# A change to a kernel

A Trainium2 kernel in raw Bass. Each change is traced through the code before it is run; then its result is given, and at the end why.

## The inputs

From the reference program:

~~~python
kernel_name = 'mk_gnn_resnorm_d4_gnn_r32_69cb88'
~~~

The reference program's inputs, by name, type and shape:

~~~text
x: float32 [3125, 128]
src: int32 [103125]
dst: int32 [103125]
edge_weight: float32 [103125]
L0_gnn_weight: float32 [128, 128]
L0_gnn_b: float32 [128]
L1_gnn_W: float32 [128, 128]
L1_gnn_att_src: float32 [4, 32]
L1_gnn_att_dst: float32 [4, 32]
L1_gnn_gat_bias: float32 [128]
L1_gnn_skip_W: float32 [128, 128]
L1_gnn_skip_b: float32 [128]
L1_gnn_ln_g: float32 [128]
L1_gnn_ln_b: float32 [128]
L2_gnn_Wq: float32 [128, 128]
L2_gnn_Wk: float32 [128, 128]
L2_gnn_Wv: float32 [128, 128]
L2_gnn_Wo: float32 [128, 128]
L3_gnn_w1_l: float32 [128, 256]
L3_gnn_w1_r: float32 [128, 256]
L3_gnn_b1: float32 [256]
L3_gnn_w2_l: float32 [256, 128]
L3_gnn_w2_r: float32 [256, 128]
L3_gnn_b2: float32 [128]
~~~

## The kernel

This version passes the check below. Parts that the changes do not touch are left out, as marked.

~~~python
from contextlib import ExitStack
import concourse.bass as bass
from concourse import mybir
F32 = mybir.dt.float32
BF16 = mybir.dt.bfloat16
I32 = mybir.dt.int32
I16 = mybir.dt.int16
ALU = mybir.AluOpType
ACT = mybir.ActivationFunctionType
AX_X = mybir.AxisListType.X
P = 128
N = 3125
D = 128
E = 103125
NT = -(-N // P)
NP = NT * P
REST = N - (NT - 1) * P
BANK = 512
CW = 400
NCW = NP // CW
# ... lines 21 to 23 left out
HEADS = 4
PAIR = 64
C = D // HEADS
# ... lines 27 to 48 left out
EXACT = 256
EPS_LN = 1e-5
# ... lines 51 to 59 left out
        self.L0_gnn_weight = ins["L0_gnn_weight"]
        self.L0_gnn_b = ins["L0_gnn_b"]
        self.L1_gnn_W = ins["L1_gnn_W"]
        self.L1_gnn_att_src = ins["L1_gnn_att_src"]
        self.L1_gnn_att_dst = ins["L1_gnn_att_dst"]
        self.L1_gnn_gat_bias = ins["L1_gnn_gat_bias"]
        self.L1_gnn_skip_W = ins["L1_gnn_skip_W"]
        self.L1_gnn_skip_b = ins["L1_gnn_skip_b"]
        self.L1_gnn_ln_g = ins["L1_gnn_ln_g"]
        self.L1_gnn_ln_b = ins["L1_gnn_ln_b"]
        self.L2_gnn_Wq = ins["L2_gnn_Wq"]
        self.L2_gnn_Wk = ins["L2_gnn_Wk"]
        self.L2_gnn_Wv = ins["L2_gnn_Wv"]
        self.L2_gnn_Wo = ins["L2_gnn_Wo"]
# ... lines 74 to 79 left out
class NormBuffers:
    def __init__(self, sb, layer):
        self.s6 = sb(f"{layer}_ln_s6", [P, NT, 6])
        self.mean = sb(f"{layer}_ln_mean", [P, NT])
        self.dif = sb(f"{layer}_ln_dif", [P, NT])
        self.var = sb(f"{layer}_ln_var", [P, NT])
        self.root = sb(f"{layer}_ln_root", [P, NT])
def edge_tables(nc, k):
    with ExitStack() as ctx:
        def sb(name, shape, dt=F32):
            return ctx.enter_context(nc.sbuf_tensor(name, shape, dt))
        def sem(name):
            return ctx.enter_context(nc.semaphore(name))
# ... lines 93 to 96 left out
        pair = sb("pair", [P, ECT, P, 2])
# ... lines 98 to 118 left out
        own = sb("own", [P, WT, 2 * P])
# ... lines 120 to 126 left out
        end = sb("end", [P, WT])
        crowd = sb("crowd", [P, WT])
        first = sb("first", [P, WT])
        more = sb("more", [P, WT])
        past = sb("past", [P, WT])
        before = sb("before", [P, WT])
        nought = sb("nought", [P, 2 * (NP - ROWS) * NP // P])
        ps = ctx.enter_context(nc.psum_tensor("ps_tab", [P, 8, BANK], F32))
# ... lines 135 to 142 left out
        block = ctx.enter_context(nc.Block())
# ... lines 144 to 220 left out
            def step(ins):
                count[0] += 1
                ins.then_inc(dve_done, 1)
                dve.wait_ge(dve_done, count[0])
# ... lines 225 to 368 left out
        def sb(name, shape, dt=F32):
            return ctx.enter_context(nc.sbuf_tensor(name, shape, dt))
        def sem(name):
            return ctx.enter_context(nc.semaphore(name))
# ... lines 373 to 376 left out
        ps = ctx.enter_context(nc.psum_tensor("bm_ps", [P, 8, BANK], F32))
        used, lows, made, copied, redo_step, redo_made, redo_used, redo_copied, redo_stored = map(
            sem, ("bm_used", "bm_lows", "bm_made", "bm_copied", "bm_redo_step", "bm_redo_made", "bm_redo_used",
                  "bm_redo_copied", "bm_redo_stored"))
        stored = [[sem(f"bm_stored{s}{h}") for h in range(2)] for s in range(2)]
        block = ctx.enter_context(nc.Block())
        WHY = "the tables' ranges lie inside the columns"
        BANKS = 4
        PER_BANK = LW // BANKS
        HALF_BANKS = BANKS // 2
        HALF_LW = LW // 2
        WIDE = 2 * SL
# ... lines 389 to 518 left out
def tile_columns(t, width=D, per_bank=4):
    return t // per_bank, (t % per_bank) * width
def flat(ps, columns=NP):
    return ps[:, :, :].rearrange("p b c -> p (b c)")[:, 0:columns]
def tiles_of(ps):
    return flat(ps).rearrange("p (t d) -> p t d", d=D)
def project(pe, ps, left, weights):
    for t in range(NT):
        b, c = tile_columns(t)
        for n, (lt, w) in enumerate(zip(left, weights)):
            last = pe.matmul(ps[:, b, c:c + D], lt[:, t * P:(t + 1) * P], w, start=n == 0, stop=True,
                             skip_group_check=n > 0)
    return last
def turn(pe, ps, nodes, ident):
    for t in range(NT):
        b, c = tile_columns(t)
        last = pe.transpose(ps[:, b, c:c + P], nodes[:, t, :], ident)
    return last
# ... lines 537 to 539 left out
        last = pe.transpose(ps[:, b, c:c + P], feats[:, t * P:(t + 1) * P], ident)
# ... lines 541 to 544 left out
class Chain:
    def __init__(self, eng, sem):
        self.eng, self.sem, self.n = eng, sem, 0
    def step(self, ins):
        self.n += 1
        ins.then_inc(self.sem, 1)
        self.eng.wait_ge(self.sem, self.n)
def normalise(dve, ch, b, src, dst, var_ready, root_ready, n):
    for t in range(NT):
        last = dve.bn_stats(b.s6[:, t, :], src[:, t, :])
# ... lines 555 to 571 left out
def normalise_rest(act, b, src, dst, var_ready, root_ready, n):
    act.wait_ge(var_ready, 2 * n - 1)
    act.activation(b.root[:], b.var[:], ACT.Sqrt).then_inc(root_ready, 1)
    act.wait_ge(var_ready, 2 * n)
    for t in range(SPLIT, NT):
        last = act.activation(dst[:, t], src[:, t], ACT.Identity, scale=b.root[:, t:t + 1], bias=b.mean[:, t:t + 1])
    last.then_inc(root_ready, 1)
# ... lines 579 to 581 left out
    rows = matrix.rearrange("(t p) c -> t p c", p=P)
# ... lines 583 to 593 left out
        def sem(what):
            return ctx.enter_context(nc.semaphore(f"{name}_{what}"))
# ... lines 596 to 599 left out
        ps = ctx.enter_context(nc.psum_tensor(f"{name}_ps", [P, 8, BANK], F32))
        loaded = [sem(f"loaded{u}") for u in range(UN)]
# ... lines 602 to 605 left out
        block = ctx.enter_context(nc.Block())
# ... lines 607 to 613 left out
        def _(sp):
            load_tiles(sp, k.count_sr, ring, used, loaded)
            if load_inv:
                sp.dma_start(inv_deg[:], k.inv_deg_d.partition_broadcast(P)).then_inc(inv_in, 16)
# ... lines 618 to 674 left out
def gcn_gat_rows(nc, k, heads, cols, e, count):
    with ExitStack() as ctx:
        def sb(name, shape, dt=F32):
            return ctx.enter_context(nc.sbuf_tensor(name, shape, dt))
        def sem(name):
            return ctx.enter_context(nc.semaphore(name))
        TWO = 2
        WIDE = TWO * P
        SUPERS = -(-NT // TWO)
        LAST = SUPERS - 1
        RINGS = 6
        BLOCKS = 2
        PIECES = -(-NT // BLOCKS)
        CUT = RINGS * BLOCKS
        ROWS = PAIR + C + 1
        FLOOR = -1.0e29
        WIDTH = D + 3 * HEADS
        GROUPS = ((0, 12), (12, 20), (20, 25))
        PLACES = (((0, 0, 3), (1, 3, 3), (2, 6, 3), (7, 9, 3)), ((0, 12, 3), (1, 15, 3), (2, 18, 2)),
                  ((4, 20, 3), (5, 23, 2)))
        PER_BANK = BANK // P
# ... lines 696 to 698 left out
        src_rows = sb("gr_src_rows", [P, HEADS, NP])
        count_t = sb("gr_count_t", [P, NT, WIDE])
# ... lines 701 to 703 left out
        XT = e_flat[:, 0:NP]
        HT = e_flat[:, NP:2 * NP]
        agg = r[:, 0, :]
        T = r[:, 1, :].rearrange("p (t d) -> p t d", d=D)
        left = e_flat[:, 0:UN * D].rearrange("p (u d) -> p u d", d=D)
        att = e_flat[:, UN * D:(UN + 2) * D].rearrange("p (s h c) -> p s h c", s=2, c=C)
        mixed = e_flat[:, (UN + 2) * D:(UN + 4) * D].rearrange("p (s h c) -> p s h c", s=2, c=C)
        ring = [src_rows[:, u, :] for u in range(HEADS)] + [
            count_t[:].rearrange("p t c -> p (t c)")[:, 0:NP]]
        gcn_w = sb("gr_gcn_w", [D, D])
        gcn_bias = sb("gr_gcn_bias", [D, 1])
        mixing = sb("gr_mixing", [D, WIDTH])
        watt = sb("gr_watt", [P, 2 * HEADS])
        eps = sb("gr_eps", [P, 1])
        norm = NormBuffers(sb, "gcn")
# ... lines 719 to 722 left out
        lift_u = sb("gr_lift_u", [P, HEADS, TWO])
        out_t = sb("gr_out_t", [P, P])
        node = sb("gr_node", [P, TWO, TWO * (C + 1)])
        ps = ctx.enter_context(nc.psum_tensor("gr_ps", [P, 8, BANK], F32))
# ... lines 727 to 733 left out
        loaded = [sem(f"gr_loaded{j}") for j in range(TWO)]
# ... lines 735 to 741 left out
        nodes_in, next_in = sem("gr_nodes_in"), sem("gr_next_in")
        block = ctx.enter_context(nc.Block())
        counts_out = k.count_sr.rearrange("(b p) c -> p b c", p=P)
        both = k.ident[0:ROWS, :].rearrange("p (q c) -> p q c", c=PAIR)[:, :, 0:C + 1]
        def need(eng, what, value):
            if not isinstance(value, int) or value > 0:
                eng.wait_ge(what, value)
        def is_super(g, which):
# ... lines 750 to 755 stand in the diff
            work(0)
            with eng.Fori(1, LAST - 1) as g:
                work(g)
            work(LAST - 1)
            work(LAST)
# ... lines 761 to 767 left out
        def _(sp):
# ... lines 769 to 775 left out
            def super_tile(g):
# ... lines 777 to 789 left out
                w = width(g) * P
                sp.dma_start(counts_out[:, :, bass.ds(g * WIDE, w)], count_t[:, :, 0:w]).then_inc(stored, 16)
# ... lines 792 to 812 stand in the diff
            sp.wait_ge(stored, SUPERS * 16)
# ... lines 814 to 824 left out
            def super_tile(g):
                for j in range(width(g)):
                    pool.wait_ge(loaded[j], g * 16 + 16)
                    own = count[:, j, bass.ds((g * TWO + j) * P, P)]
                    pool.tensor_tensor(own, own, k.ident[:], ALU.add).then_inc(looped, 1)
# ... lines 830 to 838 left out
        def _(pe):
# ... lines 840 to 860 left out
            def turn_x(n):
                pe.wait_ge(x_ready, n + 1)
                for t in range(*GROUPS[n]):
                    b, c = tile_columns(t)
                    last = pe.transpose(ps[:, b, c:c + P], k.X[:, t, :], k.ident[:])
                last.then_inc(x_turned, 1)
# ... lines 867 to 873 left out
            def turn_piece(g, h, i):
                u = g * HEADS + h
                if i == 0:
                    pe.wait_ge(ranged, u + 1)
                    need(pe, raised, u * PIECES)
                    if h == 0:
                        pe.wait_ge(taken_n, g * 5 + width(g))
                    if h == 1:
# ... lines 882 to 891 stand in the diff
                for j in range(width(g)):
# ... lines 893 to 905 left out
            def other_counts(g):
                pe.wait_ge(raised, g * (HEADS * PIECES) + PIECES)
                turn_counts(g, 1)
            def last_counts(g):
                pe.wait_ge(taken_n, g * 5 + (width(g) + 1))
# ... lines 911 to 917 stand in the diff
                u = g * HEADS + h
                pe.wait_ge(weighed, u * 2 + 1)
                need(pe, drained, u)
# ... lines 921 to 1007 left out
        def _(act):
            def mask(g, j):
                act.wait_ge(looped, g * TWO + (j + 1))
                need(act, bests, g * (2 * HEADS) - (1 - j))
# ... lines 1012 to 1021 stand in the diff
                    need(act, stored, g * 16)
                    need(act, weighed, g * (2 * HEADS) - 1)
# ... lines 1024 to 1072 left out
            def deviate(n):
                tiles = slice(*GROUPS[n])
                act.wait_ge(var_ready, n + 1)
                act.activation(norm.root[:, tiles], norm.var[:, tiles], ACT.Sqrt, scale=1.0 / D, bias=eps[:]
                               ).then_inc(root_ready, 1)
# ... lines 1078 to 1081 left out
            def take_heads(n):
                act.wait_ge(headed, n + 1)
                for b, first, tiles in PLACES[n]:
                    own = slice(first, first + tiles)
                    mixed = ps[:, b, 0:tiles * WIDTH].rearrange("p (s w) -> p s w", w=WIDTH)
                    act.activation(heads[:, :, own, 0:C].rearrange("p h s c -> p s h c"),
# ... lines 1088 to 1093 stand in the diff
                           ).then_inc(spread, 1)
            act.activation(out_t[:, 0:1], eps[:], ACT.Sqrt)
# ... lines 1096 to 1098 left out
            for b in range(NCW):
                act.wait_ge(layered, b + 1)
                act.activation(HT[:, b * CW:(b + 1) * CW], ps[:, b, 0:CW], ACT.Relu, bias=gcn_bias[:]).then_inc(rectified, 1)
            deviate(0)
            mask(0, 0)
# ... lines 1104 to 1115 stand in the diff
                for half in range(2):
                    keep_rows(h, half)
            act.activation(out_t[:, 0:1], eps[:], ACT.Exp)
            act.wait_ge(opened, 1)
            act.wait_ge(heads_out, len(GROUPS))
# ... lines 1121 to 1125 left out
        def _(dve):
# ... lines 1127 to 1168 left out
            def level(g, pair):
# ... lines 1170 to 1178 left out
                dve.wait_ge(bests, g * (2 * HEADS) + (TWO * w * pair + TWO * w))
                dve.tensor_tensor(top, best_u[:, :, 0:w], a_d8, ALU.add).then_inc(small, 1)
                dve.wait_ge(small, done + 1)
                dve.scalar_tensor_tensor(top, top, 0.2, top, ALU.mult, ALU.max).then_inc(small, 1)
                dve.wait_ge(small, done + 2)
# ... lines 1184 to 1213 stand in the diff
                    if h:
                        weigh_rest(g, h - 1)
# ... lines 1216 to 1251 left out
            best(0, 0, 0)
            best(0, 0, 1)
# ... lines 1254 to 1267 stand in the diff
        def sem(name):
            return ctx.enter_context(nc.semaphore(name))
        RING = 4
        PIECES = ((4, 0, 4), (5, 4, 4), (6, 8, 4), (4, 12, 4), (5, 16, 4), (6, 20, 4), (4, 24, 1))
        NPIECE = len(PIECES)
        FREE_AT = (0, 0, 0, 1, 2, 3, 4)
# ... lines 1274 to 1295 stand in the diff
        x_b = pair[:, 0].rearrange("p (t d) -> p t d", d=D)
        node = pair[:, 1, 0:HEADS * FULL_NODES].rearrange("p (h t c) -> p h t c", h=HEADS, c=C + 1)
        ps = ctx.enter_context(nc.psum_tensor("ar_ps", [P, 8, BANK], F32))
        loaded = [sem(f"ar_loaded{u}") for u in range(RING)]
        (big_set, left_ready, masked, scored, bounds, bounded, raised, weighed, turned, taken, summed, kept,
         held) = map(sem, ("ar_big_set", "ar_left_ready", "ar_masked", "ar_scored", "ar_bounds", "ar_bounded",
                           "ar_raised", "ar_weighed", "ar_turned", "ar_taken", "ar_summed", "ar_kept", "ar_held"))
        (w_turned, w_out, joined, joint_out, old_turned, old_out, projected, chain, nodes_used, x_b_used, var_ready,
         root_ready, mean_ready, centred, x_ready, x_turned, xt_out, query_made, query_out) = map(
# ... lines 1305 to 1310 stand in the diff
                for u in range(RING):
                    step(lap * RING + u, u, lap)
# ... lines 1313 to 1317 left out
        def _(sp):
# ... lines 1319 to 1329 left out
                    sp.wait_ge(weighed, t * 2 + (2 * RING + 2))
                    load(t + RING, u)
# ... lines 1332 to 1341 stand in the diff
            for t in range(RING):
                pool.wait_ge(query_out, min(NCW, -(-(t + 1) * P // CW)))
                copy(t, t, 0)
            pool.wait_ge(query_out, NCW)
            each_tile_of(pool, copy, 1)
        @block.tensor
        def _(pe):
# ... lines 1349 to 1361 left out
            def turn_x(n):
                pe.wait_ge(x_ready, n + 1)
                for t in range(*GROUPS[n]):
                    b, c = tile_columns(t)
                    last = pe.transpose(ps[:, b, c:c + P], k.X[:, t, :], k.ident[:])
                last.then_inc(x_turned, 1)
# ... lines 1368 to 1375 stand in the diff
                for b in range(HB):
                    cols = slice(s * HALF + b * CW, s * HALF + (b + 1) * CW)
                    last = pe.matmul(ps[:, b, 0:CW], left[:, u % RING, :], k.XT[:, cols], start=True, stop=True)
                last.then_inc(scored, 1)
            def turn_piece(t, u, i):
# ... lines 1381 to 1387 left out
                last.then_inc(turned, 1)
            def gather(t, i):
                bank, first, n = PIECES[i]
                pe.wait_ge(taken, t * NPIECE + (NPIECE + i + 1))
# ... lines 1392 to 1398 stand in the diff
            def step(t, u, lap):
                for i in range(3):
# ... lines 1401 to 1407 left out
                if exists(t, 2):
                    score(t + 2, u + 2, 0)
# ... lines 1410 to 1422 stand in the diff
            turn_x(0)
# ... lines 1424 to 1437 stand in the diff
            def mask(t, u, lap):
                act.wait_ge(loaded[u], lap * 16 + 16)
                if not isinstance(t, int) or t > 1:
                    act.wait_ge(bounds, t * 2 + 1)
                act.activation(closed[:, u % 2], counts[u], ACT.Relu, scale=-BIG, bias=big[:]).then_inc(masked, 1)
# ... lines 1443 to 1451 left out
            def step(t, u, lap):
                for i in range(3):
                    take(t, i)
                if exists(t, 2):
                    mask(t + 2, (u + 2) % RING, lap + (u + 2) // RING)
                if exists(t, 1):
# ... lines 1458 to 1471 stand in the diff
                for t in range(*GROUPS[n]):
                    last = act.activation(dst[:, t], T[:, t], ACT.Identity, scale=norm.root[:, t:t + 1],
                                          bias=norm.mean[:, t:t + 1])
                last.then_inc(ready, 1)
            def take_queries(n):
# ... lines 1477 to 1490 stand in the diff
                normalise_tiles(0, n, T, centred)
# ... lines 1492 to 1508 stand in the diff
            dve.sem_inc(weighed, 2 * RING)
            dve.sem_inc(kept, 1)
            steps = Chain(dve, chain)
# ... lines 1512 to 1527 left out
            def measure_norm(n):
                first, end = GROUPS[n]
                own = slice(first, end)
# ... lines 1531 to 1536 stand in the diff
                steps.step(dve.scalar_tensor_tensor(norm.dif[:, own], norm.dif[:, own], D / 4.0, norm.dif[:, own], ALU.mult,
                                                    ALU.mult))
                dve.tensor_tensor(norm.var[:, own], norm.var[:, own], norm.dif[:, own], ALU.add).then_inc(var_ready, 1)
# ... lines 1540 to 1574 left out
            def weigh(t, u, s):
                dve.wait_ge(raised, t * 2 + (s + 1))
                half = slice(s * HALF, (s + 1) * HALF)
                dve.tensor_tensor_reduce(out=p[:, u % 2, half], in0=p[:, u % 2, half], in1=counts[u % RING][:, half],
                                         scale=1.0, scalar=0.0, op0=ALU.mult, op1=ALU.add,
# ... lines 1580 to 1588 stand in the diff
                if exists(t, 1):
                    lowest(t + 1, u + 1, 1)
# ... lines 1591 to 1615 left out
            finish_norm(1)
            measure_norm(2)
# ... lines 1618 to 1703 stand in the diff
            return ctx.enter_context(nc.sbuf_tensor(name, shape, dt))
        def sem(name):
            return ctx.enter_context(nc.semaphore(name))
# ... lines 1707 to 1713 left out
        ps = ctx.enter_context(nc.psum_tensor("sh_ps", [P, 8, BANK], F32))
        loaded, made, hid, y_made, y_out, own_made = map(
            sem, ("sh_loaded", "sh_made", "sh_hid", "sh_y_made", "sh_y_out", "sh_own_made"))
        block = ctx.enter_context(nc.Block())
# ... lines 1718 to 1747 left out
        def _(dve):
            dve.wait_ge(y_made, 1)
            dve.tensor_copy(Y[:], tiles_of(ps)).then_inc(y_out, 1)
# ... lines 1751 to 1759 left out
def finish_sage(nc, k, agg, own_t):
    with ExitStack() as ctx:
        def sb(name, shape, dt=F32):
            return ctx.enter_context(nc.sbuf_tensor(name, shape, dt))
        def sem(name):
            return ctx.enter_context(nc.semaphore(name))
        T = sb("fs_t", [P, NT, D])
        b = NormBuffers(sb, "sage")
        ps = ctx.enter_context(nc.psum_tensor("fs_ps", [P, 8, BANK], F32))
        chain, z_ready, gated, turned, var_ready, root_ready, x_ready, stored = map(
            sem, ("fs_chain", "fs_z", "fs_gated", "fs_turned", "fs_var", "fs_root", "fs_x", "fs_stored"))
        block = ctx.enter_context(nc.Block())
# ... lines 1772 to 1780 left out
        def _(act):
            act.wait_ge(z_ready, 1)
            act.activation(agg[:], agg[:], ACT.Sigmoid).then_inc(gated, 1)
            normalise_rest(act, b, T, T, var_ready, root_ready, 1)
        @block.tensor
        def _(pe):
            pe.wait_ge(gated, 1)
            turn_back(pe, ps, agg, k.ident[:]).then_inc(turned, 1)
        @block.sync
        def _(sp):
            sp.wait_ge(x_ready, 1)
            sp.dma_start(k.out[0:(NT - 1) * P, :].rearrange("(t p) d -> p t d", p=P), T[:, 0:NT - 1, :]
                         ).then_inc(stored, 16)
            sp.dma_start(k.out[(NT - 1) * P:N, :], T[0:REST, NT - 1, :]).then_inc(stored, 16)
            sp.wait_ge(stored, 32)
# ... lines 1796 to 1800 left out
        def _(pool):
            pool.sem_clear(range(min(free), max(free) + 1))
def program(nc, ins, out):
    k = Kernel(ins, out)
    def dram(name, shape, dt=F32):
        return nc.dram_tensor(name, shape, dt, kind="Internal").ap()
# ... lines 1807 to 1815 left out
    k.inv_deg_d = dram("inv_deg_d", (NP,))
    with ExitStack() as ctx:
        def sb(name, shape, dt=F32):
            return ctx.enter_context(nc.sbuf_tensor(name, shape, dt))
        k.X = sb("X", [P, NT, D])
        k.ident = sb("ident", [P, P])
        k.zeros = sb("zeros", [P, CW], BF16)
        with ExitStack() as edges:
            def esb(name, shape, dt=F32):
                return edges.enter_context(nc.sbuf_tensor(name, shape, dt))
# ... lines 1826 to 1838 left out
        deg = sb("deg", [P, NT])
# ... lines 1840 to 1846 stand in the diff
              nc.sbuf_tensor("att_cols", [P, 3 * HEADS, NT], F32) as cols,
              nc.sbuf_tensor("exponentials", [P, NT, 2 * P], F32) as e):
# ... lines 1849 to 1857 stand in the diff
            mean_over_edges(nc, k, "sage1", k.X, agg, inv_deg, load_inv=True)
# ... lines 1859 to 1880 left out
~~~

## The check

Each version is built for the chip and then run in the instruction-level simulator with its race detector on. The run must end, and the outputs must be finite and agree with the reference within bounds. A version can fail by a data race, a semaphore race, a deadlock, NaN or inf, wrong values, a read of memory that it has not written, or a refusal by the build. The simulator fills memory that was never written with NaN and refuses most reads of bytes that still belong to an earlier tile.

## Change 1, to the kernel above

~~~diff
--- before.py
+++ after.py
@@ -750,6 +750,13 @@
             return isinstance(g, int) and g == which
         def width(g):
             return 1 if is_super(g, LAST) else TWO
+        def slot(g, h):
+            return h % TWO if is_super(g, LAST) else 0
+        def places(g, h):
+            first = slot(g, h) * P
+            return slice(first, first + (REST if is_super(g, LAST) else WIDE))
+        def rows(g):
+            return REST if is_super(g, LAST) else P
         def columns(g):
             return NP if is_super(g, LAST) else N
         def each_super(eng, work):
@@ -792,21 +799,10 @@
                 if not is_super(g, LAST):
                     for h in range(HEADS - 1):
                         store_node(g, h)
-            sp.dma_start(gcn_w[:], k.L0_gnn_weight).then_inc(weights_in, 16)
-            sp.dma_start(gcn_bias[:], k.L0_gnn_b.rearrange("(p a) -> p a", a=1)).then_inc(weights_in, 16)
-            sp.dma_start(mixing[:, 0:D], k.L1_gnn_W).then_inc(weights_in, 16)
-            for s, a in ((0, k.L1_gnn_att_src), (1, k.L1_gnn_att_dst)):
-                sp.dma_start(att[:, s].rearrange("p h c -> p (h c)"), a.rearrange("h c -> (h c)").partition_broadcast(P)
-                             ).then_inc(weights_in, 16)
             with sp.Fori(0, NT // UN) as lap:
                 for u in range(UN):
                     sp.wait_ge(gcn_used, lap * UN + (u + 1))
                     load_rows(sp, ring[u], k.weight_rs, lap * UN + u).then_inc(gcn_in[u], 16)
-            sp.dma_start(k.skip_w[:], k.L1_gnn_skip_W).then_inc(next_in, 16)
-            for n, v in enumerate((k.L1_gnn_gat_bias, k.L1_gnn_skip_b, k.L1_gnn_ln_g, k.L1_gnn_ln_b)):
-                sp.dma_start(k.vecs[:, n], v.partition_broadcast(P)).then_inc(next_in, 16)
-            for n, v in enumerate((k.L2_gnn_Wq, k.L2_gnn_Wk)):
-                sp.dma_start(k.wqk[:, n], v).then_inc(next_in, 16)
             load(0, 0)
             load(0, 1)
             each_super(sp, super_tile)
@@ -882,10 +878,12 @@
                         pe.wait_ge(taken_n, counts_done(g))
                 if i >= RINGS:
                     pe.wait_ge(raised, u * PIECES + (i - RINGS + 1))
+                n = rows(g)
                 for s in range(i * BLOCKS, min(NT, (i + 1) * BLOCKS)):
                     for j in range(width(g)):
                         c = s % BLOCKS * WIDE + j * P
-                        last = pe.transpose(ps[:, i % RINGS, c:c + P], r[:, j, s * P:(s + 1) * P], k.ident[:])
+                        last = pe.transpose(ps[:, i % RINGS, c:c + n], r[0:n, slot(g, h) + j, s * P:(s + 1) * P],
+                                            k.ident[0:n, 0:n])
                 last.then_inc(turned, 1)
             def turn_counts(g, part):
                 first, blocks = ((0, CUT), (CUT, CUT), (2 * CUT, 1))[part]
@@ -911,7 +909,8 @@
                 turn_counts(g, 2)
             def gather(g, h, s):
                 for j in range(width(g)):
-                    last = pe.matmul(ps[j * PAIR:j * PAIR + C + 1, 7, 0:P], heads[:, h, s, :], e[:, s, j * P:(j + 1) * P],
+                    c = (slot(g, h) + j) * P
+                    last = pe.matmul(ps[j * PAIR:j * PAIR + C + 1, 7, 0:rows(g)], heads[:, h, s, :], e[:, s, c:c + rows(g)],
                                      start=s == 0, stop=s == NT - 1, skip_group_check=True)
                 return last
             def gather_first(g, h):
@@ -1012,10 +1011,10 @@
                 act.activation(closed[:, j], count[:, j], ACT.Relu, scale=-BIG, bias=big[:]).then_inc(masked, 1)
             def power(g, h, i):
                 act.wait_ge(turned, (g * HEADS + h) * PIECES + (i + 1))
-                w = width(g) * P
+                w = width(g) * rows(g)
                 for s in range(i * BLOCKS, min(NT, (i + 1) * BLOCKS)):
                     c = s % BLOCKS * WIDE
-                    last = act.activation(e[:, s, 0:w], ps[:, i % RINGS, c:c + w], ACT.Exp, bias=cols[:, h, s:s + 1])
+                    last = act.activation(e[:, s, places(g, h)], ps[:, i % RINGS, c:c + w], ACT.Exp, bias=cols[:, h, s:s + 1])
                 last.then_inc(raised, 1)
             def take_counts(g, part):
                 if part == 0:
@@ -1088,6 +1087,17 @@
                                    mixed[:, :, 0:D].rearrange("p s (h c) -> p s h c", c=C), ACT.Copy)
                     last = act.activation(cols[:, :, own].rearrange("p k s -> p s k"), mixed[:, :, D:WIDTH], ACT.Copy)
                 last.then_inc(heads_out, 1)
+            act.dma_start(gcn_w[:], k.L0_gnn_weight).then_inc(weights_in, 16)
+            act.dma_start(gcn_bias[:], k.L0_gnn_b.rearrange("(p a) -> p a", a=1)).then_inc(weights_in, 16)
+            act.dma_start(mixing[:, 0:D], k.L1_gnn_W).then_inc(weights_in, 16)
+            for s, a in ((0, k.L1_gnn_att_src), (1, k.L1_gnn_att_dst)):
+                act.dma_start(att[:, s].rearrange("p h c -> p (h c)"), a.rearrange("h c -> (h c)").partition_broadcast(P)
+                             ).then_inc(weights_in, 16)
+            act.dma_start(k.skip_w[:], k.L1_gnn_skip_W).then_inc(next_in, 16)
+            for n, v in enumerate((k.L1_gnn_gat_bias, k.L1_gnn_skip_b, k.L1_gnn_ln_g, k.L1_gnn_ln_b)):
+                act.dma_start(k.vecs[:, n], v.partition_broadcast(P)).then_inc(next_in, 16)
+            for n, v in enumerate((k.L2_gnn_Wq, k.L2_gnn_Wk, k.L2_gnn_Wv, k.L2_gnn_Wo)):
+                act.dma_start(k.wjoin[:, n], v).then_inc(next_in, 16)
             act.wait_ge(set_up, 3)
             act.wait_ge(watt_step, 3)
             act.activation(wide_watt[:], watt[:, 0:HEADS].unsqueeze(2).to_broadcast([P, HEADS, P]), ACT.Copy, scale=0.8
@@ -1104,12 +1114,12 @@
             take_x(0)
             deviate(1)
             take_heads(0)
-            mask(0, 1)
             take_x(1)
             deviate(2)
             keep_rows(0, 0)
             take_x(2)
             keep_rows(0, 1)
+            mask(0, 1)
             take_heads(1)
             take_heads(2)
             for h in range(1, HEADS):
@@ -1184,30 +1194,31 @@
                 dve.scalar_tensor_tensor(floor_u[:, hs, 0:w], top, -1.25, a_d2, ALU.mult, ALU.add).then_inc(small, 1)
                 dve.wait_ge(small, done + 3)
                 dve.tensor_tensor(lift_u[:, hs, 0:w], floor_u[:, hs, 0:w], a_d8, ALU.add).then_inc(levelled, 1)
+            def slot_free(g, h):
+                return 1 if is_super(g, LAST) and h else 0
             def span(g, h):
                 u = g * HEADS + h
-                need(dve, turned, u * PIECES)
+                need(dve, turned, (u - slot_free(g, h)) * PIECES)
                 dve.wait_ge(levelled, g * TWO + (h // TWO + 1))
                 n = columns(g)
                 for j in range(width(g)):
-                    last = dve.tensor_scalar(r[:, j, 0:n], src_rows[:, h, 0:n], lift_u[:, h, j:j + 1],
+                    last = dve.tensor_scalar(r[:, slot(g, h) + j, 0:n], src_rows[:, h, 0:n], lift_u[:, h, j:j + 1],
                                              floor_u[:, h, j:j + 1], ALU.add, ALU.max)
                 last.then_inc(ranged, 1)
-            def weigh(g, first, last):
-                w = width(g) * P
-                part = e[:, first:last, 0:w]
-                dve.scalar_tensor_tensor(part, part, 1.0, count_t[:, first:last, 0:w], ALU.min, ALU.mult
+            def weigh(g, h, first, last):
+                part = e[:, first:last, places(g, h)]
+                dve.scalar_tensor_tensor(part, part, 1.0, count_t[:, first:last, places(g, 0)], ALU.min, ALU.mult
                                          ).then_inc(weighed, 1)
             def weigh_first(g, h):
                 dve.wait_ge(raised, (g * HEADS + h) * PIECES + RINGS)
                 if h == 0:
                     dve.wait_ge(taken_n, g * 5 + width(g))
-                weigh(g, 0, CUT)
+                weigh(g, h, 0, CUT)
             def weigh_rest(g, h):
                 dve.wait_ge(raised, (g * HEADS + h) * PIECES + PIECES)
                 if h == 0:
                     dve.wait_ge(taken_n, counts_done(g))
-                weigh(g, CUT, NT)
+                weigh(g, h, CUT, NT)
             def super_tile(g):
                 for h in range(HEADS):
                     span(g, h)
@@ -1254,14 +1265,31 @@
             best(0, 1, 0)
             best(0, 1, 1)
             level(0, 0)
-            each_super(dve, super_tile)
-            weigh_rest(LAST, HEADS - 1)
-            dve.wait_ge(next_in, 7 * 16)
+            super_tile(0)
+            with dve.Fori(1, LAST - 1) as g:
+                super_tile(g)
+            super_tile(LAST - 1)
+            span(LAST, 0)
+            weigh_rest(LAST - 1, HEADS - 1)
+            best(LAST, 2, 0)
+            span(LAST, 1)
+            weigh_first(LAST, 0)
+            best(LAST, 3, 0)
+            level(LAST, 1)
+            weigh_rest(LAST, 0)
+            span(LAST, 2)
+            weigh_first(LAST, 1)
+            weigh_rest(LAST, 1)
+            span(LAST, 3)
+            for h in range(2, HEADS):
+                weigh_first(LAST, h)
+                weigh_rest(LAST, h)
+            dve.wait_ge(next_in, 9 * 16)
             dve.wait_ge(turned_n, counts_done(LAST))
             dve.wait_ge(masked, LAST * TWO + 1)
             dve.tensor_tensor(count[:, 0].rearrange("p (t d) -> p t d", d=D), k.X[:],
                               k.vecs[:, 3].unsqueeze(1).to_broadcast([P, NT, D]), ALU.add)
-def attend_rows(nc, k, acc_t, z, deg, pair):
+def attend_rows(nc, k, deg, pair):
     with ExitStack() as ctx:
         def sb(name, shape, dt=F32):
             return ctx.enter_context(nc.sbuf_tensor(name, shape, dt))
@@ -1274,22 +1302,33 @@
         LAPS = NT // RING - 1
         GROUPS = ((0, 12), (12, 20), (20, 25))
         CHUNKS = ((0, 1, 2), (3, 4, 5), (6, 7))
-        CHUNK_BANK = (0, 1, 2, 3, 4, 7, 5, 6)
+        CHUNK_BANK = (0, 1, 2, 3, 4, 7, 4, 7)
+        PER_BANK = BANK // D
+        VALUES = -(-NT // PER_BANK)
+        VALUES_FIRST = 3
+        NG = len(GROUPS)
+        SHARE = 15
         QN = sb("ar_qn", [P, NP])
         more = sb("ar_counts", [P, RING - 2, NP])
         counts = [more[:, 0], more[:, 1], pair[:, 0], pair[:, 1]]
         left = sb("ar_left", [P, RING, P])
         closed = sb("ar_closed", [P, 2, NP], BF16)
         big = sb("ar_big", [P, 1])
-        eps = sb("ar_eps", [P, 1])
+        eps = sb("ar_eps", [P, 2])
         spare = sb("ar_spare", [P, 1])
         p = sb("ar_p", [P, 2, NP])
         low_u = sb("ar_low_u", [P, 2, 2])
         low = sb("ar_low", [P, 2, 1])
         z_u = sb("ar_z_u", [P, 2, 2])
         pt = sb("ar_pt", [P, NPIECE, BANK])
-        wqk_t = sb("ar_wqk_t", [D, 2, D])
-        joint = sb("ar_joint", [D, D])
+        turned_w = sb("ar_turned_w", [D, 3, D])
+        joint = sb("ar_joint", [D, 2, D])
+        values = sb("ar_values", [P, NT, D])
+        mixed = sb("ar_mixed", [P, NT, D])
+        z = sb("ar_z", [P, 2])
+        inv_t = sb("ar_inv_t", [NT, P])
+        most = sb("ar_most", [P, 1])
+        most_all = sb("ar_most_all", [1, 1])
         inv = sb("ar_inv", [P, HEADS, NT])
         norm = NormBuffers(sb, "gat")
         T = p[:, 0].rearrange("p (t d) -> p t d", d=D)
@@ -1305,6 +1344,9 @@
             sem, ("ar_w_turned", "ar_w_out", "ar_joined", "ar_joint_out", "ar_old_turned", "ar_old_out", "ar_projected",
                   "ar_chain", "ar_nodes_used", "ar_x_b_used", "ar_var", "ar_root", "ar_mean", "ar_centred", "ar_x_ready",
                   "ar_x_turned", "ar_xt_out", "ar_query_made", "ar_query_out"))
+        (values_made, values_out, mixed_step, last_by_dve, last_by_act, deg_ready, deg_turned, deg_copied, deg_stored) = map(
+            sem, ("ar_values_made", "ar_values_out", "ar_mixed_step", "ar_last_by_dve", "ar_last_by_act", "ar_deg_ready", "ar_deg_turned",
+                  "ar_deg_copied", "ar_deg_stored"))
         block = ctx.enter_context(nc.Block())
         def each_tile_of(eng, step, first=0):
             with eng.Fori(first, LAPS) as lap:
@@ -1332,10 +1374,14 @@
             for t in range(LAPS * RING, NT - RING):
                 sp.wait_ge(weighed, t * 2 + (2 * RING + 2))
                 load(t + RING, t % RING)
+            sp.wait_ge(deg_copied, 1)
+            sp.dma_start(k.inv_deg_d.rearrange("(t p) -> t p", p=P), inv_t[:]).then_inc(deg_stored, 16)
+            sp.wait_ge(deg_stored, 16)
         @block.gpsimd
         def _(pool):
             pool.memset(big[:], BIG).then_inc(big_set, 1)
-            pool.memset(eps[:], EPS_LN).then_inc(big_set, 1)
+            pool.memset(eps[:, 0:1], EPS_LN).then_inc(big_set, 1)
+            pool.memset(eps[:, 1:2], EPS_LN / 4).then_inc(big_set, 1)
             def copy(t, u, lap):
                 pool.wait_ge(scored, t * 2 + 2)
                 pool.tensor_copy(left[:, u, :], QN[:, bass.ds(t * P, P)]).then_inc(left_ready, 1)
@@ -1368,8 +1414,15 @@
             def queries(n):
                 pe.wait_ge(xt_out, n + 1)
                 for b in CHUNKS[n]:
-                    pe.matmul(ps[:, CHUNK_BANK[b], 0:CW], joint[:], k.XT[:, b * CW:(b + 1) * CW], start=True, stop=True
+                    pe.matmul(ps[:, CHUNK_BANK[b], 0:CW], joint[:, 0], k.XT[:, b * CW:(b + 1) * CW], start=True, stop=True
                               ).then_inc(query_made, 1)
+            def make_values(j):
+                if j > 3:
+                    pe.wait_ge(values_out, j - 3)
+                for t in range(j * PER_BANK, min(NT, (j + 1) * PER_BANK)):
+                    last = pe.matmul(ps[:, 4 + j % 4, t % PER_BANK * D:(t % PER_BANK + 1) * D], k.XT[:, t * P:(t + 1) * P],
+                                     joint[:, 1], start=True, stop=True)
+                last.then_inc(values_made, 1)
             def score(t, u, s):
                 pe.wait_ge(left_ready, t + 1)
                 pe.wait_ge(bounds, t * 2 + (s + 2))
@@ -1392,7 +1445,7 @@
                 if i == 0:
                     pe.wait_ge(kept, t + 1)
                 for j in range(n):
-                    last = pe.matmul(ps[:, 7, 0:P], k.X[:, first + j, :], pt[:, i, j * P:(j + 1) * P],
+                    last = pe.matmul(ps[:, 7, 0:D], pt[:, i, j * P:(j + 1) * P], values[:, first + j, :],
                                      start=first + j == 0, stop=first + j == NT - 1, skip_group_check=True)
                 if i == NPIECE - 1:
                     last.then_inc(summed, 1)
@@ -1410,13 +1463,14 @@
                 turn_piece(t, u, 6)
                 for i in range(3, NPIECE):
                     gather(t, i)
-            for n in range(2):
-                last = pe.transpose(ps[:, 7, n * D:(n + 1) * D], k.wqk[:, n], k.ident[:])
+            for n in range(3):
+                last = pe.transpose(ps[:, 7, n * D:(n + 1) * D], k.wjoin[:, n], k.ident[:])
             last.then_inc(w_turned, 1)
             for n in range(len(GROUPS)):
                 turn_old(n)
             pe.wait_ge(w_out, 1)
-            pe.matmul(ps[:, 7, 2 * D:3 * D], wqk_t[:, 0], wqk_t[:, 1], start=True, stop=True).then_inc(joined, 1)
+            pe.matmul(ps[:, 7, 0:D], turned_w[:, 0], turned_w[:, 1], start=True, stop=True)
+            pe.matmul(ps[:, 7, D:2 * D], turned_w[:, 2], k.wjoin[:, 3], start=True, stop=True).then_inc(joined, 1)
             for n in range(len(GROUPS)):
                 skip(n)
             pe.wait_ge(joint_out, 1)
@@ -1424,14 +1478,35 @@
             queries(0)
             turn_x(1)
             queries(1)
-            pe.wait_ge(query_out, 5)
+            turn_x(2)
+            pe.wait_ge(query_out, 4)
             score(0, 0, 0)
-            turn_x(2)
+            pe.wait_ge(query_out, 6)
             queries(2)
+            pe.wait_ge(xt_out, NG)
             score(0, 0, 1)
+            pe.wait_ge(query_out, NCW)
+            for j in range(VALUES_FIRST):
+                make_values(j)
             score(1, 1, 0)
-            pe.wait_ge(query_out, NCW)
+            for j in range(VALUES_FIRST, VALUES):
+                make_values(j)
+            pe.wait_ge(values_out, VALUES)
             each_tile_of(pe, step)
+            pe.wait_ge(kept, NT + 1)
+            pe.wait_ge(deg_ready, 2)
+            pe.transpose(ps[0:NT, 7, 0:P], deg[:], k.ident[:])
+            pe.transpose(ps[0:1, 7, P:2 * P], most[:], k.ident[:]).then_inc(deg_turned, 1)
+            pe.wait_ge(taken, NT * NPIECE + NPIECE)
+            for n in range(NG):
+                if n < 2:
+                    pe.wait_ge(last_by_dve, n + 1)
+                if n > 0:
+                    pe.wait_ge(last_by_act, n)
+                for t in range(*GROUPS[n]):
+                    b, c = tile_columns(t)
+                    last = pe.transpose(ps[:, b, c:c + P], k.X[:, t, :], k.ident[:])
+                last.then_inc(x_turned, 1)
         @block.scalar
         def _(act):
             act.sem_inc(taken, NPIECE)
@@ -1458,14 +1533,14 @@
                     raise_halves(t + 1, u + 1)
                 for i in range(3, NPIECE):
                     take(t, i)
-            def take_turned(n, turned_by, out):
+            def take_turned(n, turned_by, out, before=0):
                 first, end = GROUPS[n]
-                act.wait_ge(turned_by, n + 1)
+                act.wait_ge(turned_by, before + n + 1)
                 act.activation(k.XT[:, first * P:end * P], flat(ps)[:, first * P:end * P], ACT.Copy).then_inc(out, 1)
             def deviate(layer, n):
                 tiles = slice(*GROUPS[n])
                 act.wait_ge(var_ready, layer * len(GROUPS) + n + 1)
-                act.activation(norm.root[:, tiles], norm.var[:, tiles], ACT.Sqrt, scale=1.0 / D, bias=eps[:]
+                act.activation(norm.root[:, tiles], norm.var[:, tiles], ACT.Sqrt, scale=1.0 / D, bias=eps[:, 0:1]
                                ).then_inc(root_ready, 1)
             def normalise_tiles(layer, n, dst, ready):
                 act.wait_ge(mean_ready, layer * len(GROUPS) + n + 1)
@@ -1477,14 +1552,20 @@
                 for b in CHUNKS[n]:
                     act.wait_ge(query_made, b + 1)
                     act.activation(QN[:, b * CW:(b + 1) * CW], ps[:, CHUNK_BANK[b], 0:CW], ACT.Copy).then_inc(query_out, 1)
-            act.wait_ge(big_set, 2)
-            act.activation(spare[:], eps[:], ACT.Sqrt)
+            def take_values(j):
+                first, end = j * PER_BANK, min(NT, (j + 1) * PER_BANK)
+                act.wait_ge(values_made, j + 1)
+                act.activation(values[:, first:end].rearrange("p t d -> p (t d)"), ps[:, 4 + j % 4, 0:(end - first) * D],
+                               ACT.Copy).then_inc(values_out, 1)
+            act.wait_ge(big_set, 3)
+            act.activation(spare[:], eps[:, 0:1], ACT.Sqrt)
             act.wait_ge(w_turned, 1)
-            act.activation(wqk_t[:].rearrange("p n d -> p (n d)"), ps[:, 7, 0:2 * D], ACT.Copy).then_inc(w_out, 1)
+            act.activation(turned_w[:].rearrange("p n d -> p (n d)"), ps[:, 7, 0:3 * D], ACT.Copy).then_inc(w_out, 1)
             for n in range(len(GROUPS)):
                 take_turned(n, old_turned, old_out)
             act.wait_ge(joined, 1)
-            act.activation(joint[:], ps[:, 7, 2 * D:3 * D], ACT.Copy, scale=-float(D) ** -0.5).then_inc(joint_out, 1)
+            act.activation(joint[:, 0], ps[:, 7, 0:D], ACT.Copy, scale=-float(D) ** -0.5)
+            act.activation(joint[:, 1], ps[:, 7, D:2 * D], ACT.Copy, scale=0.5).then_inc(joint_out, 1)
             mask(0, 0, 0)
             for n in range(len(GROUPS)):
                 deviate(0, n)
@@ -1492,17 +1573,32 @@
             mask(1, 1, 0)
             deviate(1, 0)
             normalise_tiles(1, 0, k.X, x_ready)
+            deviate(1, 1)
             take_turned(0, x_turned, xt_out)
-            deviate(1, 1)
             take_queries(0)
+            deviate(1, 2)
             take_turned(1, x_turned, xt_out)
-            deviate(1, 2)
             take_queries(1)
             take_turned(2, x_turned, xt_out)
-            act.activation(spare[:], eps[:], ACT.Exp)
             take_queries(2)
+            act.activation(spare[:], eps[:, 0:1], ACT.Exp)
+            for j in range(VALUES_FIRST):
+                take_values(j)
             raise_halves(0, 0)
+            for j in range(VALUES_FIRST, VALUES):
+                take_values(j)
             each_tile_of(act, step)
+            act.activation(spare[:], eps[:, 0:1], ACT.Sqrt)
+            act.wait_ge(var_ready, 2 * NG + 1)
+            act.activation(norm.root[:], norm.var[:], ACT.Sqrt, scale=1.0 / D, bias=eps[:, 1:2]).then_inc(root_ready, 1)
+            act.wait_ge(mean_ready, 2 * NG + 1)
+            for first, end in ((SHARE, GROUPS[1][1]), GROUPS[2]):
+                for t in range(first, end):
+                    last = act.activation(k.X[:, t], mixed[:, t], ACT.Identity, scale=norm.root[:, t:t + 1],
+                                          bias=norm.mean[:, t:t + 1])
+                last.then_inc(last_by_act, 1)
+            for n in range(NG):
+                take_turned(n, x_turned, xt_out, NG)
         @block.vector
         def _(dve):
             dve.sem_inc(bounds, 2)
@@ -1531,6 +1627,8 @@
                 for t in range(first, end):
                     last = dve.bn_stats(norm.s6[:, t, :], T[:, t, :])
                 steps.step(last)
+                spread_norm(own)
+            def spread_norm(own):
                 dve.tensor_tensor(norm.mean[:, own], norm.s6[:, own, 1], norm.s6[:, own, 4], ALU.add)
                 dve.tensor_tensor(norm.dif[:, own], norm.s6[:, own, 1], norm.s6[:, own, 4], ALU.subtract)
                 steps.step(dve.tensor_tensor(norm.var[:, own], norm.s6[:, own, 2], norm.s6[:, own, 5], ALU.add))
@@ -1580,9 +1678,18 @@
                                          accum_out=z_u[:, u % 2, s:s + 1]).then_inc(weighed, 1)
             def keep(t, u):
                 dve.wait_ge(weighed, t * 2 + (2 * RING + 2))
-                dve.tensor_copy(z[:, bass.ds(t, 1), :], z_u[:, u % 2].unsqueeze(1))
+                dve.tensor_scalar(z[:, 0:1], z_u[:, u % 2, 0:1], z_u[:, u % 2, 1:2], 1e-30, ALU.add, ALU.max
+                                  ).then_inc(mixed_step, 1)
+                dve.wait_ge(mixed_step, t * 3 + 1)
+                dve.reciprocal(z[:, 1:2], z[:, 0:1]).then_inc(mixed_step, 1)
+                dve.wait_ge(mixed_step, t * 3 + 2)
                 dve.wait_ge(summed, t + 1)
-                dve.tensor_copy(acc_t[:, bass.ds(t * P, P)], ps[:, 7, 0:P]).then_inc(kept, 1)
+                own = mixed[:, bass.ds(t, 1), :]
+                dve.scalar_tensor_tensor(own, ps[:, 7, 0:D].unsqueeze(1), z[:, 1:2], k.X[:, bass.ds(t, 1), :], ALU.mult,
+                                         ALU.add).then_inc(kept, 1)
+                dve.wait_ge(kept, t + 2)
+                dve.bn_stats(norm.s6[:, bass.ds(t, 1), :].rearrange("p t c -> p (t c)"),
+                             own.rearrange("p t d -> p (t d)")).then_inc(mixed_step, 1)
             def measure(t, u):
                 dve.tensor_reduce(deg[:, bass.ds(t, 1)], counts[u % RING], AX_X, ALU.add)
             def step(t, u, lap):
@@ -1618,86 +1725,35 @@
             centre(1, 2)
             finish_norm(2)
             lowest(0, 0, 0)
-            measure(0, 0)
             lowest(0, 0, 1)
             bound(0, 0)
+            measure(0, 0)
             weigh(0, 0, 0)
             weigh(0, 0, 1)
             lowest(1, 1, 0)
             measure(1, 1)
             each_tile_of(dve, step)
-            dve.wait_ge(kept, NT + 1)
-def finish_attention(nc, k, acc_t, z, deg):
-    with ExitStack() as ctx:
-        def sb(name, shape, dt=F32):
-            return ctx.enter_context(nc.sbuf_tensor(name, shape, dt))
-        def sem(name):
-            return ctx.enter_context(nc.semaphore(name))
-        wv = sb("fa_wv", [D, D])
-        wo = sb("fa_wo", [D, D])
-        wv_t = sb("fa_wv_t", [D, D])
-        wvo = sb("fa_wvo", [D, D])
-        inv = sb("fa_inv", [P, NT])
-        inv_t = sb("fa_inv_t", [NT, P])
-        most = sb("fa_most", [P, 1])
-        most_all = sb("fa_most_all", [1, 1])
-        T = sb("fa_t", [P, NT, D])
-        b = NormBuffers(sb, "att")
-        ps = ctx.enter_context(nc.psum_tensor("fa_ps", [P, 8, BANK], F32))
-        loaded, joined, copied, projected, chain, var_ready, root_ready, x_ready, x_turned = map(
-            sem, ("fa_loaded", "fa_joined", "fa_copied", "fa_projected", "fa_chain", "fa_var", "fa_root", "fa_x",
-                  "fa_turned"))
-        deg_ready, deg_turned, deg_copied, stored = map(sem, ("fa_deg_ready", "fa_deg_turned", "fa_deg_copied",
-                                                               "fa_stored"))
-        block = ctx.enter_context(nc.Block())
-        @block.sync
-        def _(sp):
-            sp.dma_start(wv[:], k.L2_gnn_Wv).then_inc(loaded, 16)
-            sp.dma_start(wo[:], k.L2_gnn_Wo).then_inc(loaded, 16)
-            sp.wait_ge(deg_copied, 1)
-            sp.dma_start(k.inv_deg_d.rearrange("(t p) -> t p", p=P), inv_t[:]).then_inc(stored, 16)
-            sp.wait_ge(stored, 16)
-        @block.tensor
-        def _(pe):
-            pe.wait_ge(loaded, 32)
-            pe.transpose(ps[:, 0, 0:D], wv[:], k.ident[:]).then_inc(joined, 1)
-            pe.wait_ge(deg_ready, 2)
-            pe.transpose(ps[0:NT, 7, 0:P], deg[:], k.ident[:])
-            pe.transpose(ps[0:1, 7, P:2 * P], most[:], k.ident[:]).then_inc(deg_turned, 1)
-            pe.wait_ge(copied, 1)
-            pe.matmul(ps[:, 1, 0:D], wv_t[:], wo[:], start=True, stop=True).then_inc(joined, 1)
-            pe.wait_ge(copied, 2)
-            project(pe, ps, [acc_t], [wvo[:]]).then_inc(projected, 1)
-            pe.wait_ge(x_ready, 1)
-            turn(pe, ps, k.X, k.ident[:]).then_inc(x_turned, 1)
-        @block.scalar
-        def _(act):
-            for n, joint in enumerate((wv_t, wvo)):
-                act.wait_ge(joined, n + 1)
-                act.activation(joint[:], ps[:, n, 0:D], ACT.Copy).then_inc(copied, 1)
-            normalise_rest(act, b, T, k.X, var_ready, root_ready, 1)
-            act.wait_ge(x_turned, 1)
-            act.activation(k.XT[:, 0:NP], flat(ps), ACT.Copy)
-        @block.vector
-        def _(dve):
-            ch = Chain(dve, chain)
+            dve.wait_ge(mixed_step, NT * 3)
+            spread_norm(slice(0, NT))
             dve.tensor_reduce(most[:], deg[:], AX_X, ALU.max).then_inc(deg_ready, 1)
+            dve.wait_ge(root_ready, 2 * NG + 1)
+            steps.step(dve.reciprocal(norm.root[:], norm.root[:]))
+            dve.scalar_tensor_tensor(norm.mean[:], norm.mean[:], -0.5, norm.root[:], ALU.mult, ALU.mult
+                                     ).then_inc(mean_ready, 1)
+            dve.wait_ge(mean_ready, 2 * NG + 1)
+            for first, end in (GROUPS[0], (GROUPS[1][0], SHARE)):
+                for t in range(first, end):
+                    last = dve.tensor_scalar(k.X[:, t, :], mixed[:, t, :], norm.root[:, t:t + 1], norm.mean[:, t:t + 1],
+                                             ALU.mult, ALU.add)
+                last.then_inc(last_by_dve, 1)
             dve.wait_ge(deg_ready, 1)
-            ch.step(dve.tensor_scalar(deg[:], deg[:], 1.0, None, ALU.max))
+            steps.step(dve.tensor_scalar(deg[:], deg[:], 1.0, None, ALU.max))
             dve.reciprocal(deg[:], deg[:]).then_inc(deg_ready, 1)
             dve.wait_ge(deg_turned, 1)
             dve.tensor_copy(inv_t[:], ps[0:NT, 7, 0:P]).then_inc(deg_copied, 1)
-            ch.step(dve.tensor_reduce(most_all[:], ps[0:1, 7, P:2 * P], AX_X, ALU.max))
-            ch.step(dve.tensor_scalar(most_all[:], most_all[:], float(EXACT), None, ALU.is_gt))
-            ch.step(dve.tensor_copy(k.many[:], most_all[:]))
-            ch.step(dve.tensor_tensor(inv[:], z[:, :, 0], z[:, :, 1], ALU.add))
-            ch.step(dve.tensor_scalar(inv[:], inv[:], 1e-30, None, ALU.max))
-            ch.step(dve.reciprocal(inv[:], inv[:]))
-            dve.wait_ge(projected, 1)
-            ch.step(dve.tensor_tensor(T[:], tiles_of(ps), inv[:].unsqueeze(2).to_broadcast([P, NT, D]), ALU.mult))
-            ch.step(dve.scalar_tensor_tensor(T[:], k.X[:], 2.0, T[:], ALU.mult, ALU.add))
-            normalise(dve, ch, b, T[:], k.X[:], var_ready, root_ready, 1)
-            dve.sem_inc(x_ready, 1)
+            steps.step(dve.tensor_reduce(most_all[:], ps[0:1, 7, P:2 * P], AX_X, ALU.max))
+            steps.step(dve.tensor_scalar(most_all[:], most_all[:], float(EXACT), None, ALU.is_gt))
+            steps.step(dve.tensor_copy(k.many[:], most_all[:]))
 def sage_hidden(nc, k, agg, Y, own_t):
     with ExitStack() as ctx:
         def sb(name, shape, dt=F32):
@@ -1840,7 +1896,7 @@
         k.many = sb("many", [1, 1], I32)
         k.skip_w = sb("skip_w", [D, D])
         k.vecs = sb("vecs", [P, 4, D])
-        k.wqk = sb("wqk", [D, 2, D])
+        k.wjoin = sb("wjoin", [D, 4, D])
         k.last_node = sb("last_node", [P, HEADS, C + 1])
         pair = sb("count_pair", [P, 2, NP])
         with (nc.sbuf_tensor("heads", [P, HEADS, NT, C + 1], F32) as heads,
@@ -1849,9 +1905,7 @@
             gcn_gat_rows(nc, k, heads, cols, e, pair)
         clear_semaphores(nc)
         k.XT = sb("XT", [P, NP])
-        with nc.sbuf_tensor("acc_t", [P, NP], F32) as acc_t, nc.sbuf_tensor("att_z", [P, NT, 2], F32) as z:
-            attend_rows(nc, k, acc_t, z, deg, pair)
-            finish_attention(nc, k, acc_t, z, deg)
+        attend_rows(nc, k, deg, pair)
         clear_semaphores(nc)
         inv_deg, own_t = pair[:, 0], pair[:, 1]
         with nc.sbuf_tensor("Y", [P, NT, D], F32) as Y, nc.sbuf_tensor("agg3", [P, NP], F32) as agg:
~~~

### Trace

1. Hunks in order.
   - New helpers `slot`, `places` and `rows`. For LAST (g=12, REST=3125-3072=53) a head uses slot h%2 of `r` and `e`, with 53 rows.
   - The SP weight DMAs move to ACT, and `next_in` grows from 7 to 9 DMAs.
   - `turn_piece`, `gather`, `power`, `span` and `weigh` use the slots. `mask(0,1)` moves later.
   - The DVE tail for LAST is spelled out.
   - attend_rows: `CHUNK_BANK`, `joint` with two halves, `values`, `mixed`, and semaphores `values_made` through `deg_stored`. `gather` now multiplies pt by values, `keep` mixes per tile, and a tail does the norm, deg and XT.
   - finish_attention goes, and `k.wqk` becomes `k.wjoin`.

2. Slots of `r`. `span(LAST,h)` writes r[:, h%2, 0:NP] and waits `turned >= (u - slot_free)*PIECES`. h=0 waits for all of super tile 11. h=1 (slot 1, last read by head 3 of tile 11) waits (u-1)*13, which covers all of tile 11. h=2 (slot 0, read by h=0) waits (u-1)*13, which covers h=0. h=3 covers h=1. No write overtakes a read.

3. Shapes for LAST. The transpose takes r[0:53, slot, 128 columns] with ident[0:53,0:53] to ps[:, bank, c:c+53]. `power` reads w=53 into e[:, s, slot*128 : +53]. `weigh` takes the same places times count_t[..., 0:53]. `gather` reads e at (slot+0)*128 for 53 and writes ps[0:33, 7, 0:53]. All agree. For other g, slot=0, rows=128 and places=0:256, as before.

4. Bank 7 columns 53..127 for LAST: are they read unwritten? The draining lines are left out. Earlier super tiles wrote 0:128 there. A starting matmul clears has_written bits and not data, as the Trainium skill's PSUM page states, so those columns hold finite values of older tiles. They can only reach padding nodes 3125..3199, whose counts are zero.

5. DVE tail. The order is span0, rest(11,3), best2, span1, first0, best3, level1, rest0, span2, first1, rest1, span3, first2, rest2, first3, rest3. `weighed` is incremented in the order u*2+1, u*2+2, so PE's waits keep their meaning. `level(LAST,1)` waits bests 96+(2+2)=100: best(LAST,0) and best(LAST,1) would have to come from super_tile(11), whose lines are partly left out, and the other two are printed. span2 needs levelled 26, and level1 stands before it. span2's `turned` covers h=0, whose first and rest weighs are already issued; span3's covers h=1, likewise. No cycle appears. Whether super_tile also held a drain is not printed.

6. `e` overwrites. power(LAST,2,i) overwrites slot 0 of h=0 only after PE turned h=2, and the one-head-deep pipeline puts gather(LAST,0) before that. Two slots only widen the distance.

7. ACT DMAs. There are five on `weights_in`, as before. `next_in` has 1+4+4=9, and DVE waits 9*16. `att` sits at e_flat 640..895, inside XT. Its use comes before `watt_step` 3, which ACT waits for, and take_x comes later. Plain DMAs on ACT are legal. `mask(0,1)` now follows keep_rows(0,1). The DVE bests come after it there, and they need these rows in any case, so nothing ACT waits for in between hangs on masked 2.

8. attend_rows space: shared X, XT, pair and small ones are about 57.8 KB; QN 12.8, more 25.6, closed 12.8, p 25.6, pt 14.3, values and mixed 25.6, the rest about 6.5 KB. About 181 KB, well under about 208 KiB.

9. Weights. Three transposes go into bank 7 0:384, ACT copies them, and PE waits w_out before writing 0:256. joint0 = Wq Wk^T scaled, joint1 = Wv Wo * 0.5. ACT reads after `joined`, which follows the second matmul. The second `start` clears bits only, and nothing accumulates.

10. Queries and banks. queries(1) writes banks 3, 4, 7; turn_x(1) used 3, 4 and xt_out 2 freed them. turn_x(2) writes banks 5, 6 after x_ready 3. score(0,0,0) writes banks 0-3 after query_out 4 (chunks 0-3 taken), and reads XT 0:1600, which needs group 1; ACT's take_turned(1) precedes take_queries(1). queries(2) reuses 4 and 7 after query_out 6. score(0,0,1) reads XT 1600:3200 after xt_out 3.

11. Values. VALUES=7 over banks 4,5,6,7,4,5,6. After query_out 8, banks 4 and 7 are free; 5 and 6 were freed by xt_out 3. j=4 waits values_out 1, j=6 waits 3. score(1,1,0) needs bounds 4 from DVE's lowest(0,0,1), which needs nothing later of ACT. ACT takes 0..2, raise_halves(0,0), then 3..6. raise_halves needs DVE's bound, which needs score(0,0,1), already issued. PE waits values_out 7 before piece turns and bank 7 gathers. No cycle.

12. `gather`: lhsT=pt [source, target], rhs=values [source, D], giving out [target, D]. `keep(t)` takes mixed_step 3t+1, 3t+2, then bn_stats to 3t+3. `kept` is preset to 1, reaches t+2 at keep, and the DVE wait matches. DVE then waits 75. mixed = X + 0.5*attn/z, the old 2X+attn halved, and eps/4 keeps the normalisation equal. One PSUM operand, pointer scalar in SBUF: legal.

13. Norm tail. var_ready 6+1 and root_ready 6+1 match the waits at 7. mean_ready 7 needs six earlier increments. DVE itself waits mean_ready >= 7 after its own single increment. `centre` and `finish_norm` are not printed; would groups 1 and 2 of layer 1 raise it? normalise_tiles waits layer*3+n+1, numbering every group, which suggests one per group but does not show it. This stays a residual risk.

14. Last normalisation. DVE does tiles 0..11 and 12..14, ACT 15..19 and 20..24. PE waits (dve 1), (dve 2, act 1), (act 2). Banks 0-3 were last read by DVE before that, and 4-6 by ACT's take (taken 182 waited). ACT then waits x_turned 4, 5, 6. XT's former readers on PE finished earlier in order.

15. deg. DVE's max precedes the in-place clamp by the deg_ready 1 wait. PE waits kept 26 and deg_ready 2 before writing bank 7. DVE's path to deg_ready 2 needs only root_ready from ACT. SP waits deg_copied and its own store. The removed block's `loaded` 32 wait is covered by `next_in` in the earlier block.

16. Weighing: the riskiest new access is banks 4 and 7 reused for chunks, values and gathers, closed by waits such as `pe.wait_ge(query_out, 6)`, `pe.wait_ge(query_out, NCW)` and `pe.wait_ge(values_out, VALUES)`. The unseen increments of mean_ready and the unseen part of super_tile leave some doubt. No printed line gives a fault, so the forecast is a pass.

Verdict before the run: it passes the check (chance of passing: 78 in 100).

### Result

The version passed the check.

## Why change 1 passed

A near version failed with a data race:

~~~text
RaceCondition: Single-core race (core 0)
READ(X) without proper synchronization with prior op WRITE(X) which is Activation instruction #2156, but this READ is only synchronized with Activation instructions through #2155.
Prior Instruction I-7425 : ACT Activation wait:S[ar_mean]>=7 out=[dt.float32@X_set+1920:[[3200, 128], [1, 128]]] in=[dt.float32@ar_mixed_set+1920:[[3200, 128], [1, 128]], dt.float32@gat_ln_mean_set+15:[[25, 128], [1, 1]], dt.float32@gat_ln_root_set+15:[[25, 128], [1, 1]], 0] func=ActivationFunctionType.Identity 
[cut]
~~~

From that version to this one:

~~~diff
--- before.py
+++ after.py
@@ -1345,6 +1345,6 @@
                   "ar_chain", "ar_nodes_used", "ar_x_b_used", "ar_var", "ar_root", "ar_mean", "ar_centred", "ar_x_ready",
                   "ar_x_turned", "ar_xt_out", "ar_query_made", "ar_query_out"))
-        (values_made, values_out, mixed_step, mixed_done, deg_ready, deg_turned, deg_copied, deg_stored) = map(
-            sem, ("ar_values_made", "ar_values_out", "ar_mixed_step", "ar_mixed_done", "ar_deg_ready", "ar_deg_turned",
+        (values_made, values_out, mixed_step, last_by_dve, last_by_act, deg_ready, deg_turned, deg_copied, deg_stored) = map(
+            sem, ("ar_values_made", "ar_values_out", "ar_mixed_step", "ar_last_by_dve", "ar_last_by_act", "ar_deg_ready", "ar_deg_turned",
                   "ar_deg_copied", "ar_deg_stored"))
         block = ctx.enter_context(nc.Block())
@@ -1500,5 +1500,8 @@
             pe.wait_ge(taken, NT * NPIECE + NPIECE)
             for n in range(NG):
-                pe.wait_ge(x_ready, NG + n + 1)
+                if n < 2:
+                    pe.wait_ge(last_by_dve, n + 1)
+                if n > 0:
+                    pe.wait_ge(last_by_act, n)
                 for t in range(*GROUPS[n]):
                     b, c = tile_columns(t)
@@ -1590,9 +1593,9 @@
             act.activation(norm.root[:], norm.var[:], ACT.Sqrt, scale=1.0 / D, bias=eps[:, 1:2]).then_inc(root_ready, 1)
             act.wait_ge(mean_ready, 2 * NG + 1)
-            for n, (first, end) in enumerate(GROUPS):
-                for t in range(max(first, SHARE), end):
+            for first, end in ((SHARE, GROUPS[1][1]), GROUPS[2]):
+                for t in range(first, end):
                     last = act.activation(k.X[:, t], mixed[:, t], ACT.Identity, scale=norm.root[:, t:t + 1],
                                           bias=norm.mean[:, t:t + 1])
-            last.then_inc(x_ready, 1)
+                last.then_inc(last_by_act, 1)
             for n in range(NG):
                 take_turned(n, x_turned, xt_out, NG)
@@ -1739,10 +1742,9 @@
                                      ).then_inc(mean_ready, 1)
             dve.wait_ge(mean_ready, 2 * NG + 1)
-            for n, (first, end) in enumerate(GROUPS):
-                for t in range(first, min(end, SHARE)):
+            for first, end in (GROUPS[0], (GROUPS[1][0], SHARE)):
+                for t in range(first, end):
                     last = dve.tensor_scalar(k.X[:, t, :], mixed[:, t, :], norm.root[:, t:t + 1], norm.mean[:, t:t + 1],
                                              ALU.mult, ALU.add)
-                if first < SHARE:
-                    last.then_inc(x_ready, 1)
+                last.then_inc(last_by_dve, 1)
             dve.wait_ge(deg_ready, 1)
             steps.step(dve.tensor_scalar(deg[:], deg[:], 1.0, None, ALU.max))
~~~

The place that could most easily break is the second write of `k.X`, which two engines share. DVE writes tiles 0..11 and 12..14; ACT writes 15..19 and 20..24 (`SHARE = 15`). PE's group 1, tiles 12..19, has two producers.

The near version counted both engines on `x_ready`. After the earlier normalisations it stood at 3. DVE added two and ACT one, after its last tile. PE's wait for group 1 was `NG + n + 1` = 5, which DVE's two increments satisfy while ACT may still be writing tiles 15..19. The message shows this: the prior write is an ACT Activation at `X_set+1920`, and 1920 = 15 * 128 is tile 15, ACT's first. The reader is cut off; it is likely PE's transpose of that tile.

The passing version gives each producer its own semaphore. Group 1 waits `last_by_dve` 2 and `last_by_act` 1, and the latter is raised only by the Activation on tile 19. Group 0 needs only `last_by_dve` 1; group 2 needs `last_by_act` 2. The Trainium skill's PSUM page calls the ScalarE and VectorE queues strict FIFO, so an increment on the last tile of a range stands for the earlier ones. The deciding rule comes from the code's counts, confirmed by the message: a sum over two engines does not say which one finished where one engine's increments alone could meet the wait.

On a chip. No chip run of this version is shown, and a pass in the simulator leaves that open.

The trace in hindsight. The forecast was right. Step 14 decided it: it lists the tile split and the waits "(dve 1), (dve 2, act 1), (act 2)", which match each group's writers. Step 16 named the PSUM bank reuse as the riskiest access rather than this shared write of `k.X`. Steps 4, 5, 6 and 13 rested partly on left-out lines; the pass settles the doubts about `mean_ready` and about the rest of `super_tile` for the simulator.

To carry over. When a change splits one buffer's writes between two engines, check for each reader which engine wrote each tile, and whether one engine's increments alone could meet a wait on a shared semaphore.
